# First full version of the fused perceiver layer: streamed cross-attention, causal self-attention and top-2 expert FFN in raw engine programs with hand-placed SBUF and semaphores

A Trainium2 kernel in raw Bass, reviewed for correctness before it was run.

## The reference

~~~python
import numpy as np
import jax
import jax.numpy as jnp
def _softmax(x, axis=-1):
    return jax.nn.softmax(x, axis=axis)
def _gelu(x):
    return jax.nn.gelu(x, approximate=True)
def _silu(x):
    return jax.nn.silu(x)
def _sigmoid(x):
    return jax.nn.sigmoid(x)
def _layernorm(x, axis=-1, eps=1e-05):
    m = jnp.mean(x, axis=axis, keepdims=True)
    v = jnp.var(x, axis=axis, keepdims=True)
    return (x - m) / jnp.sqrt(v + eps)
def _scatter_add(tgt, idx, src, axis=0):
    return tgt.at[idx].add(src)
def _segment_sum(src, seg, n):
    return jax.ops.segment_sum(src, seg, n)
kernel_name = 'mk_perceiver_d1_seqx_r2_c8b27d'
def setup_inputs(seed: int=0):
    np.random.seed(seed)
    _w = jnp.asarray
    def _rec_inputs():
        import jax
        import jax.numpy as jnp
        _rk = jax.random.key(seed)
        x = 7.22e-05 + 1 * jax.random.normal(jax.random.fold_in(_rk, 1), (1, 512, 512), jnp.float32)
        _lenS = 512 - jax.random.randint(jax.random.fold_in(_rk, 7), (1,), 0, max(1, 512 // 4) + 1, jnp.int32)
        _lenS2 = 8192 - jax.random.randint(jax.random.fold_in(_rk, 8), (1,), 0, max(1, 8192 // 4) + 1, jnp.int32)
        _ctx_1024P = jax.random.normal(jax.random.fold_in(_rk, 11), (1, 16, 512), jnp.float32)
        _ctx_1024c = jax.random.dirichlet(jax.random.fold_in(_rk, 511), 0.3 * jnp.ones((16,), jnp.float32), (1, 8192))
        _ctx_1024t = jnp.einsum('bsk,bkd->bsd', _ctx_1024c, _ctx_1024P)
        _ctx_1024t = _ctx_1024t * jax.lax.rsqrt(jnp.mean(jnp.square(_ctx_1024t)) + 1e-12) * 0.953939
        ctx_1024 = 4.13588e-05 + 0.999923 * (_ctx_1024t + 0.3 * jax.random.normal(jax.random.fold_in(_rk, 611), (1, 8192, 512), jnp.float32))
        fside_BxSxS2_0 = -1.47943e-05 + 1.00017 * jax.random.normal(jax.random.fold_in(_rk, 12), (1, 512, 8192), jnp.float32)
        return (x, ctx_1024, fside_BxSxS2_0)
    x, ctx_1024, fside_BxSxS2_0 = _rec_inputs()
    def _L0_xattn_setup():
        import jax, jax.numpy as jnp
        import numpy as np
        D = 512
        key = jax.random.key(seed)
        ks = jax.random.split(key, 13)
        B, S, d = (4, 1024, D)
        inp = {'q_in': jax.random.normal(ks[0], (B, S, d), jnp.float32), 'k_in': jax.random.normal(ks[1], (B, S, d), jnp.float32), 'v_in': jax.random.normal(ks[2], (B, S, d), jnp.float32), 'phi_risk': jax.random.normal(ks[3], (B, S, S), jnp.float32), 'phi_prio': jax.random.normal(ks[4], (B, S, S), jnp.float32), 'phi_impl': jax.random.normal(ks[5], (B, S, S), jnp.float32), 'Wq': jax.random.normal(ks[6], (d, d), jnp.float32) / np.sqrt(d), 'bq': jax.random.normal(ks[7], (d,), jnp.float32) * 0.01, 'Wk': jax.random.normal(ks[8], (d, d), jnp.float32) / np.sqrt(d), 'bk': jax.random.normal(ks[9], (d,), jnp.float32) * 0.01, 'Wv': jax.random.normal(ks[10], (d, d), jnp.float32) / np.sqrt(d), 'bv': jax.random.normal(ks[11], (d,), jnp.float32) * 0.01, 'beta_risk': jnp.float32(0.1), 'beta_prio': jnp.float32(0.1), 'beta_impl': jnp.float32(0.1)}
        return inp
    _L0_xattn_all = _L0_xattn_setup()
    _L0_xattn_in = {k: v for k, v in _L0_xattn_all.items() if k in ('Wq', 'bq', 'Wk', 'bk', 'Wv', 'bv', 'beta_risk', 'beta_prio', 'beta_impl')}
    del _L0_xattn_all
    def _L0_attn_setup():
        import jax, jax.numpy as jnp
        import numpy as np
        import math
        DIM = 512
        ATTN_DIM = 512
        B, S = (2, 2048)
        key = jax.random.key(seed)
        k1, k2, k3 = jax.random.split(key, 3)
        x = jax.random.normal(k1, (B, S, DIM), dtype=jnp.float32)
        W_qkv = jax.random.normal(k2, (3 * ATTN_DIM, DIM), dtype=jnp.float32) * (1.0 / math.sqrt(DIM))
        b_qkv = jax.random.normal(k3, (3 * ATTN_DIM,), dtype=jnp.float32) * 0.01
        return {'x': x, 'W_qkv': W_qkv, 'b_qkv': b_qkv}
    _L0_attn_all = _L0_attn_setup()
    _L0_attn_in = {k: v for k, v in _L0_attn_all.items() if k in ('W_qkv', 'b_qkv')}
    del _L0_attn_all
    def _L0_ffn_setup():
        import jax, jax.numpy as jnp
        import numpy as np
        HIDDEN_SIZE = 512
        NUM_EXPERTS = 8
        MOE_INTERMEDIATE_SIZE = 704
        NUM_EXPERTS_PER_TOK = 2
        SHARED_EXPERT_INTERMEDIATE_SIZE = 1408
        B, T = (2, 512)
        W_SCALE = 0.02
        key = jax.random.key(seed)
        ks = jax.random.split(key, 8)
        H, E, I, SI = (HIDDEN_SIZE, NUM_EXPERTS, MOE_INTERMEDIATE_SIZE, SHARED_EXPERT_INTERMEDIATE_SIZE)
        return {'x': jax.random.normal(ks[0], (B, T, H), jnp.float32), 'gate_w': jax.random.normal(ks[1], (E, H), jnp.float32) * W_SCALE, 'experts_gate_up': jax.random.normal(ks[2], (E, 2 * I, H), jnp.float32) * W_SCALE, 'experts_down': jax.random.normal(ks[3], (E, H, I), jnp.float32) * W_SCALE, 'shared_gate_w': jax.random.normal(ks[4], (SI, H), jnp.float32) * W_SCALE, 'shared_up_w': jax.random.normal(ks[5], (SI, H), jnp.float32) * W_SCALE, 'shared_down_w': jax.random.normal(ks[6], (H, SI), jnp.float32) * W_SCALE, 'shared_expert_gate_w': jax.random.normal(ks[7], (1, H), jnp.float32) * W_SCALE}
    _L0_ffn_all = _L0_ffn_setup()
    _L0_ffn_in = {k: v for k, v in _L0_ffn_all.items() if k in ('gate_w', 'experts_gate_up', 'experts_down', 'shared_gate_w', 'shared_up_w', 'shared_down_w', 'shared_expert_gate_w')}
    del _L0_ffn_all
    return {'x': x, 'ctx_1024': ctx_1024, 'fside_BxSxS2_0': fside_BxSxS2_0, 'L0_xattn_Wq': _L0_xattn_in['Wq'], 'L0_xattn_bq': _L0_xattn_in['bq'], 'L0_xattn_Wk': _L0_xattn_in['Wk'], 'L0_xattn_bk': _L0_xattn_in['bk'], 'L0_xattn_Wv': _L0_xattn_in['Wv'], 'L0_xattn_bv': _L0_xattn_in['bv'], 'L0_xattn_beta_risk': _L0_xattn_in['beta_risk'], 'L0_xattn_beta_prio': _L0_xattn_in['beta_prio'], 'L0_xattn_beta_impl': _L0_xattn_in['beta_impl'], 'L0_attn_W_qkv': _L0_attn_in['W_qkv'], 'L0_attn_b_qkv': _L0_attn_in['b_qkv'], 'L0_ffn_gate_w': _L0_ffn_in['gate_w'], 'L0_ffn_experts_gate_up': _L0_ffn_in['experts_gate_up'], 'L0_ffn_experts_down': _L0_ffn_in['experts_down'], 'L0_ffn_shared_gate_w': _L0_ffn_in['shared_gate_w'], 'L0_ffn_shared_up_w': _L0_ffn_in['shared_up_w'], 'L0_ffn_shared_down_w': _L0_ffn_in['shared_down_w'], 'L0_ffn_shared_expert_gate_w': _L0_ffn_in['shared_expert_gate_w']}
def reference(x, ctx_1024, fside_BxSxS2_0, L0_xattn_Wq, L0_xattn_bq, L0_xattn_Wk, L0_xattn_bk, L0_xattn_Wv, L0_xattn_bv, L0_xattn_beta_risk, L0_xattn_beta_prio, L0_xattn_beta_impl, L0_attn_W_qkv, L0_attn_b_qkv, L0_ffn_gate_w, L0_ffn_experts_gate_up, L0_ffn_experts_down, L0_ffn_shared_gate_w, L0_ffn_shared_up_w, L0_ffn_shared_down_w, L0_ffn_shared_expert_gate_w):
    import jax
    import jax.numpy as jnp
    def _L0_xattn_ref(q_in, k_in, v_in, phi_risk, phi_prio, phi_impl, Wq, bq, Wk, bk, Wv, bv, beta_risk, beta_prio, beta_impl):
        import jax, jax.numpy as jnp
        import numpy as np
        D = 512
        d = q_in.shape[-1]
        scale = jnp.asarray(d, q_in.dtype) ** (-0.5)
        Q = q_in @ Wq.T + bq
        K = k_in @ Wk.T + bk
        V = v_in @ Wv.T + bv
        att = jnp.einsum('bsd,btd->bst', Q, K) * scale
        att = att + beta_risk * phi_risk + beta_prio * phi_prio - beta_impl * phi_impl
        w = jax.nn.softmax(att, axis=-1)
        return jnp.einsum('bst,btd->bsd', w, V)
    def _L0_attn_ref(x, W_qkv, b_qkv):
        import jax, jax.numpy as jnp
        import numpy as np
        import math
        DIM = 512
        ATTN_DIM = 512
        B, S = (2, 2048)
        b, s, d = x.shape
        qkv = jnp.einsum('bsd,ed->bse', x, W_qkv) + b_qkv
        q, k, v = jnp.split(qkv, 3, axis=-1)
        score = jnp.einsum('bqd,bkd->bqk', q, k)
        causal = jnp.tril(jnp.ones((s, s), dtype=bool))
        score = jnp.where(causal, score, -jnp.inf)
        attn = jax.nn.softmax(score / math.sqrt(ATTN_DIM), axis=-1)
        y = jnp.einsum('bqk,bkd->bqd', attn, v)
        return y
    def _L0_ffn_ref(x, gate_w, experts_gate_up, experts_down, shared_gate_w, shared_up_w, shared_down_w, shared_expert_gate_w):
        import jax, jax.numpy as jnp
        import numpy as np
        HIDDEN_SIZE = 512
        NUM_EXPERTS = 8
        MOE_INTERMEDIATE_SIZE = 704
        NUM_EXPERTS_PER_TOK = 2
        SHARED_EXPERT_INTERMEDIATE_SIZE = 1408
        B, T = (2, 512)
        W_SCALE = 0.02
        Bx, Tx, H = x.shape
        E = gate_w.shape[0]
        I = experts_down.shape[2]
        x_flat = x.reshape(Bx * Tx, H)
        logits = x_flat @ gate_w.T
        scores = jax.nn.softmax(logits, axis=-1)
        _, topk_ids = jax.lax.top_k(scores, NUM_EXPERTS_PER_TOK)
        in_topk = jax.nn.one_hot(topk_ids, E, dtype=x.dtype).sum(axis=1)
        w = scores * in_topk
        gu = jnp.einsum('nh,eih->nei', x_flat, experts_gate_up)
        g, u = (gu[..., :I], gu[..., I:])
        h = jax.nn.silu(g) * u
        expert_out = jnp.einsum('nei,ehi->neh', h, experts_down)
        out = jnp.einsum('neh,ne->nh', expert_out, w)
        shared = jax.nn.silu(x_flat @ shared_gate_w.T) * (x_flat @ shared_up_w.T) @ shared_down_w.T
        shared_weight = jax.nn.sigmoid(x_flat @ shared_expert_gate_w.T)
        out = out + shared_weight * shared
        return out.reshape(Bx, Tx, H)
    x = x + _L0_xattn_ref(_layernorm(x, axis=-1), ctx_1024, ctx_1024, fside_BxSxS2_0, fside_BxSxS2_0, fside_BxSxS2_0, L0_xattn_Wq, L0_xattn_bq, L0_xattn_Wk, L0_xattn_bk, L0_xattn_Wv, L0_xattn_bv, L0_xattn_beta_risk, L0_xattn_beta_prio, L0_xattn_beta_impl)
    x = x + _L0_attn_ref(_layernorm(x, axis=-1), L0_attn_W_qkv, L0_attn_b_qkv)
    x = x + _L0_ffn_ref(_layernorm(x, axis=-1), L0_ffn_gate_w, L0_ffn_experts_gate_up, L0_ffn_experts_down, L0_ffn_shared_gate_w, L0_ffn_shared_up_w, L0_ffn_shared_down_w, L0_ffn_shared_expert_gate_w)
    return x
_drawn_inputs = setup_inputs
def setup_inputs(seed=0):
    import zlib
    import numpy as np
    out = dict(_drawn_inputs(seed))
    spreads = {}
    factors = {'fside_BxSxS2_0': 8.0,
     'L0_xattn_bq': 8.0,
     'L0_xattn_bk': 64.0,
     'L0_xattn_bv': 5.258,
     'L0_attn_b_qkv': 7.116,
     'L0_ffn_gate_w': 4.688,
     'L0_ffn_experts_gate_up': 3.941,
     'L0_ffn_experts_down': 3.93,
     'L0_ffn_shared_expert_gate_w': 55.206,
     'L0_ffn_shared_gate_w': 3.16,
     'L0_ffn_shared_up_w': 3.115,
     'L0_ffn_shared_down_w': 3.096}
    for name, (base, spread) in spreads.items():
        noise = np.random.default_rng([zlib.crc32(name.encode()), seed]).standard_normal(out[name].shape)
        drawn = base * np.exp(spread * noise) if base else spread * noise
        out[name] = jnp.asarray(drawn.astype(out[name].dtype))
    for name, factor in factors.items():
        out[name] = (out[name] * factor).astype(out[name].dtype)
    return out
~~~

## The kernel

A first version; none has passed the check yet.

The kernel computes the whole layer in one launch. Cross-attention folds Wk into the queries, keeps all 64 score tiles in SBUF, takes an exact maximum, then streams the context again for the weighted sum and applies Wv once. Large products use float32r high and low parts in three terms to keep near-fp32 accuracy. The FFN streams 55 weight tiles in five groups of eleven, scales the hidden activations by the routing weight and accumulates every tile in four PSUM banks that are first opened with zero matmuls.

~~~python
from contextlib import ExitStack
import concourse.bass as bass
from concourse import mybir
F32 = mybir.dt.float32
F32R = mybir.dt.float32r
ALU = mybir.AluOpType
ACT = mybir.ActivationFunctionType
AX_X = mybir.AxisListType.X
P = 128
D = 512
S = 512
T = 8192
KC = D // P
ST = S // P
CT = T // P
U = 4
E = 8
NI = 704
GROUPS = E // 2 + 1
GT = 2 * NI // P
MIX = NI // P
WB = 3 * (E // 2) + 1
EPS = 1e-5
SCALE = float(D) ** -0.5
NEG = -1.0e30
WB_BANKS = (4, 6, 7)
HL = 3
SB = 4
CREDIT = 3
def perceiver_layer(nc, x_in, stream1, ctx_in, wq_in, wk_in, wv_in, wqkv_in, gate_in, ffn_in,
                    cols_in, bv_in, bqkv_in, betas_in, out):
    with ExitStack() as scope:
        KB = 1024
        base = 16512
        def at(name, shape, dt, kb):
            return nc.alloc_sbuf_tensor_at(name, shape, dt, offset=base + int(kb * KB))
        def sem(name):
            return scope.enter_context(nc.semaphore(name))
        x = at("x", [P, ST, D], F32, 0)
        ident = at("ident", [P, P], F32, 8)
        ones = at("ones", [P, P], F32, 8.5)
        causal = at("causal", [P, P], F32, 9)
        lower = at("lower", [P, E * E], F32, 9.5)
        gate = at("gate", [P, KC, E + 1], F32, 9.75)
        cols = at("cols", [P, 20], F32, 10)
        stats = at("stats", [P, ST, 6], F32, 10.125)
        mv = at("mv", [P, ST, 2], F32, 10.25)
        std = at("std", [P, ST], F32, 10.3125)
        rstd = at("rstd", [P, ST], F32, 10.34375)
        beta = at("beta", [P, 1], F32, 10.375)
        mcol = at("mcol", [P, ST], F32, 10.40625)
        nbias = at("nbias", [P, ST], F32, 10.4375)
        rowsum = at("rowsum", [P, ST], F32, 10.46875)
        rinv = at("rinv", [P, ST], F32, 10.5)
        betas = at("betas", [P, 3], F32, 10.53125)
        lg = at("lg", [P, ST, E + 1], F32, 10.5625)
        ex = at("ex", [P, ST, E + 1], F32, 10.75)
        wn = at("wn", [P, ST, E + 1], F32, 11)
        rank = at("rank", [P, ST, E], F32, 11.25)
        qk_hi = at("qk_hi", [P, KC, S], F32R, 12)
        qk_lo = at("qk_lo", [P, KC, S], F32R, 20)
        runmax = at("runmax", [P, S], F32, 28)
        shift = at("shift", [P, S], F32, 30)
        ring1 = at("ring1", [P, U, 2, D], F32, 32)
        ring2 = at("ring2", [P, U, D], F32, 48)
        c_hi = at("c_hi", [P, 2, D], F32R, 56)
        c_lo = at("c_lo", [P, 2, D], F32R, 60)
        p32 = at("p32", [P, 2, S], F32, 64)
        p_hi = at("p_hi", [P, 2, S], F32R, 68)
        p_lo = at("p_lo", [P, 2, S], F32R, 72)
        att = at("att", [P, CT, S], F32, 76)
        expsum = at("expsum", [P, S], F32, 204)
        qb = at("qb", [P, S], F32, 204)
        zero16 = at("zero16", [P, P], mybir.dt.bfloat16, 206)
        wq = at("wq", [P, KC, D], F32, 116)
        wk = at("wk", [P, KC, D], F32, 124)
        ln_a = at("ln_a", [P, ST, D], F32, 132)
        lnT_a = at("lnT_a", [P, KC, S], F32, 140)
        qT_a = at("qT_a", [P, KC, S], F32, 148)
        qk32 = at("qk32", [P, KC, S], F32, 156)
        bkb = at("bkb", [P, KC, P], F32, 164)
        shift_t = at("shift_t", [P, S], F32, 32)
        diag = at("diag", [P, ST, P], F32, 34)
        bv_b = at("bv_b", [P, D], F32, 170)
        wv = at("wv", [P, KC, D], F32, 76)
        wqkv = at("wqkv", [P, KC, 3 * D], F32, 84)
        rsum_b = at("rsum_b", [P, S], F32, 28)
        ln = at("ln", [P, ST, D], F32, 174)
        lnT = at("lnT", [P, KC, S], F32, 182)
        cT = at("cT", [P, KC, S], F32, 190)
        qT = at("qT", [P, KC, S], F32, 12)
        kT = at("kT", [P, KC, S], F32, 20)
        v = at("v", [P, ST, D], F32, 32)
        probs = at("probs", [P, ST, S], F32, 40)
        pT = at("pT", [P, ST, S], F32, 48)
        bqkv_b = at("bqkv_b", [P, D], F32, 198)
        raw = at("raw", [P, GT, 3, D], F32, 108)
        w_hi = at("w_hi", [P, HL, 3, D], F32R, 12)
        w_lo = at("w_lo", [P, HL, 3, D], F32R, 30)
        gated = at("gated", [P, 2, S], F32, 48)
        hid32 = at("hid32", [P, 2, S], F32, 52)
        h_hi = at("h_hi", [P, 2, S], F32R, 56)
        h_lo = at("h_lo", [P, 2, S], F32R, 60)
        ln3T = at("ln3T", [P, KC, S], F32, 64)
        l_hi = at("l_hi", [P, KC, S], F32R, 182)
        l_lo = at("l_lo", [P, KC, S], F32R, 190)
        wb = at("wb", [P, WB, S], F32, 76)
        wT = at("wT", [P, S], F32, 102)
        sel = at("sel", [P, WB, P], F32, 198)
        cmp_gt = at("cmp_gt", [P, ST, E * E], F32, 72)
        cmp_ge = at("cmp_ge", [P, ST, E * E], F32, 73)
        ps = scope.enter_context(nc.psum_tensor("ps", [P, 8, 512], F32))
        x_loaded, wqk_loaded, small_loaded = sem("x_loaded"), sem("wqk_loaded"), sem("small_loaded")
        wv_loaded, wqkv_loaded, bqkv_loaded, out_stored = sem("wv_loaded"), sem("wqkv_loaded"), sem("bqkv_loaded"), sem("out_stored")
        ring1_full = [sem(f"ring1_full{s}") for s in range(U)]
        ring2_full = [sem(f"ring2_full{s}") for s in range(U)]
        raw_full = [sem(f"raw_full{s}") for s in range(GT)]
        pool_step, dve_step = sem("pool_step"), sem("dve_step")
        consts_ready = sem("consts_ready")
        var_ready, std_ready, ln_ready = sem("var_ready"), sem("std_ready"), sem("ln_ready")
        lnT_psum, lnT_ready = sem("lnT_psum"), sem("lnT_ready")
        q_psum, q_ready, qk_psum, qk_ready = sem("q_psum"), sem("q_ready"), sem("qk_psum"), sem("qk_ready")
        bkb_ready, qb_psum = sem("bkb_ready"), sem("qb_psum")
        hi1_ready, lo1_ready, s_psum = sem("hi1_ready"), sem("lo1_ready"), sem("s_psum")
        att_ready, max_done = sem("att_ready"), sem("max_done")
        maxT_psum, diag_ready, maxb_psum, shift_ready = sem("maxT_psum"), sem("diag_ready"), sem("maxb_psum"), sem("shift_ready")
        shifted, exp_done, p_hi_ready, p_lo_ready, summed = sem("shifted"), sem("exp_done"), sem("p_hi_ready"), sem("p_lo_ready"), sem("summed")
        hi2_ready, lo2_ready, pv_done = sem("hi2_ready"), sem("lo2_ready"), sem("pv_done")
        sum_psum, cT_ready, o_psum, x_ready = sem("sum_psum"), sem("cT_ready"), sem("o_psum"), sem("x_ready")
        qkv_psum, qk2_ready, v_ready = sem("qkv_psum"), sem("qk2_ready"), sem("v_ready")
        sc_psum, nbias_ready, probs_ready, pT_psum, pT_ready, y_psum = sem("sc_psum"), sem("nbias_ready"), sem("probs_ready"), sem("pT_psum"), sem("pT_ready"), sem("y_psum")
        split3_ready, logit_psum, logit_ready, gexp_ready, wn_ready = sem("split3_ready"), sem("logit_psum"), sem("logit_ready"), sem("gexp_ready"), sem("wn_ready")
        wT_psum, wT_ready, wb_psum, wb_even, wb_odd = sem("wT_psum"), sem("wT_ready"), sem("wb_psum"), sem("wb_even"), sem("wb_odd")
        whi_ready, wlo_ready, g_psum, u_psum = sem("whi_ready"), sem("wlo_ready"), sem("g_psum"), sem("u_psum")
        silu_done, prod_done, hid_done, hhi_ready, h_ready, down_done = sem("silu_done"), sem("prod_done"), sem("hid_done"), sem("hhi_ready"), sem("h_ready"), sem("down_done")
        y_ready = sem("y_ready")
        def split_reuse(j):
            return 2 if j < 2 else 5 if j == 2 else HL
        def pair_reuse(j):
            return 1 if j == 0 else 3 if j == 1 else 2
        block = scope.enter_context(nc.Block())
        @block.sync
        def _(sp):
            sp.dma_start(x[:, :, :], x_in.rearrange("(t p) d -> p t d", p=P)).then_inc(x_loaded, 16)
            sp.dma_start(wq[:, :, :], wq_in).then_inc(wqk_loaded, 16)
            sp.dma_start(wk[:, :, :], wk_in).then_inc(wqk_loaded, 16)
            for s in range(U):
                sp.dma_start(ring1[:, s, :, :], stream1[s]).then_inc(ring1_full[s], 16)
            with sp.Fori(1, CT // U) as g:
                for s in range(U):
                    sp.wait_ge(att_ready, g * U + (s - U + 1 + SB))
                    sp.dma_start(ring1[:, s, :, :], stream1[g * U + s]).then_inc(ring1_full[s], 16)
            for s in range(U):
                sp.dma_start(ring2[:, s, :], ctx_in[s]).then_inc(ring2_full[s], 16)
            with sp.Fori(1, CT // U) as g:
                for s in range(U):
                    sp.wait_ge(lo2_ready, g * U + (s - U + 1))
                    sp.dma_start(ring2[:, s, :], ctx_in[g * U + s]).then_inc(ring2_full[s], 16)
            sp.wait_ge(exp_done, 16)
            sp.dma_start(wv[:, :, :], wv_in).then_inc(wv_loaded, 16)
            sp.dma_start(wqkv[:, :, :], wqkv_in).then_inc(wqkv_loaded, 16)
            for j in range(GT):
                sp.wait_ge(exp_done, 19 + 3 * j)
                sp.dma_start(raw[:, j, :, :], ffn_in[j]).then_inc(raw_full[j], 16)
            with sp.Fori(1, GROUPS) as g:
                for j in range(GT):
                    sp.wait_ge(wlo_ready, g * GT + (j - GT + 1))
                    sp.dma_start(raw[:, j, :, :], ffn_in[g * GT + j]).then_inc(raw_full[j], 16)
            for st in range(ST):
                sp.wait_ge(y_ready, st + 1)
                sp.dma_start(out[st * P:(st + 1) * P, :], x[:, st, :]).then_inc(out_stored, 16)
            sp.wait_ge(out_stored, 16 * ST)
        @block.gpsimd
        def _(pool):
            steps = [0]
            def step(ins):
                steps[0] += 1
                ins.then_inc(pool_step, 1)
                pool.wait_ge(pool_step, steps[0])
            step(pool.memset(ident[:, :], 0.0))
            step(pool.affine_select(out=ident[:, :], in_=ident[:, :], compare_op=ALU.not_equal, fill=1.0,
                                    base=0, pattern=[[-1, P]], channel_multiplier=1))
            step(pool.memset(ones[:, :], 1.0))
            step(pool.memset(causal[:, :], 0.0))
            step(pool.affine_select(out=causal[:, :], in_=causal[:, :], compare_op=ALU.is_ge, fill=NEG,
                                    base=0, pattern=[[-1, P]], channel_multiplier=1))
            step(pool.memset(lower[:, :], 1.0))
            low = lower[:, :].rearrange("p (e j) -> p e j", j=E)
            pool.affine_select(out=low, in_=low, compare_op=ALU.is_gt, fill=0.0,
                               base=0, pattern=[[1, E], [-1, E]], channel_multiplier=0).then_inc(consts_ready, 1)
            with pool.Fori(0, CT // U) as g:
                for s in range(U):
                    pool.wait_ge(hi1_ready, g * U + (s + 1))
                    pool.tensor_tensor(c_lo[:, s % 2, :], ring1[:, s, 0, :], c_hi[:, s % 2, :].bitcast(F32),
                                       ALU.subtract).then_inc(lo1_ready, 1)
            pool.wait_ge(shift_ready, 1)
            with pool.Fori(0, CT // U) as g:
                rows = att[:, bass.ds(g * U, U), :]
                pool.tensor_tensor(rows, rows, shift[:, :].unsqueeze(1).to_broadcast([P, U, S]),
                                   ALU.add).then_inc(shifted, 1)
            with pool.Fori(0, GROUPS) as g:
                for j in range(GT):
                    pool.wait_ge(whi_ready, g * GT + (j + 1))
                    pool.tensor_tensor(w_lo[:, j % HL, :, :], raw[:, j, :, :], w_hi[:, j % HL, :, :].bitcast(F32),
                                       ALU.subtract).then_inc(wlo_ready, 1)
        @block.scalar
        def _(act):
            act.dma_start(cols[:, 0:16], cols_in).then_inc(small_loaded, 16)
            act.dma_start(betas[:, :], betas_in.to_broadcast([P, 3])).then_inc(small_loaded, 16)
            act.dma_start(gate[:, :, :], gate_in).then_inc(small_loaded, 16)
            act.dma_start(bv_b[:, :], bv_in.to_broadcast([P, D])).then_inc(small_loaded, 16)
            def root(n):
                act.wait_ge(var_ready, n)
                act.activation(std[:, :], mv[:, :, 1], ACT.Sqrt).then_inc(std_ready, 1)
            def evacuate_lnT(n, to, bank):
                for k in range(KC):
                    act.wait_ge(lnT_psum, (n - 1) * KC + k + 1)
                    act.activation(to[:, k, :], ps[:, bank + k, :], ACT.Copy).then_inc(lnT_ready, 1)
            root(1)
            evacuate_lnT(1, lnT_a, 4)
            act.wait_ge(small_loaded, 64)
            for e in range(KC):
                act.wait_ge(q_psum, e + 1)
                act.activation(qT_a[:, e, :], ps[:, e, :], ACT.Identity, bias=cols[:, e:e + 1]).then_inc(q_ready, 1)
            with act.Fori(0, CT // U) as g:
                for s in range(U):
                    act.wait_ge(s_psum, g * U + (s + 1))
                    act.wait_ge(ring1_full[s], g * 16 + 16)
                    act.activation(c_hi[:, s % 2, :], ring1[:, s, 0, :], ACT.Copy).then_inc(hi1_ready, 1)
            act.wait_ge(s_psum, CT + 2)
            with act.Fori(0, CT // U) as g:
                for s in range(U):
                    act.wait_ge(pv_done, g * U + (s + 1))
                    act.wait_ge(ring2_full[s], g * 16 + 16)
                    act.activation(c_hi[:, s % 2, :], ring2[:, s, :], ACT.Copy).then_inc(hi2_ready, 1)
                    if s == 0:
                        act.wait_ge(shifted, g + 1)
                    act.wait_ge(summed, g * U + (s + 1))
                    act.activation(p32[:, s % 2, :], att[:, g * U + s, :], ACT.Exp).then_inc(exp_done, 1)
                    act.wait_ge(exp_done, g * U + (s + 1))
                    act.activation(p_hi[:, s % 2, :], p32[:, s % 2, :], ACT.Copy).then_inc(p_hi_ready, 1)
            act.wait_ge(sum_psum, 1)
            act.dma_start(bqkv_b[:, :], bqkv_in.to_broadcast([P, D])).then_inc(bqkv_loaded, 16)
            root(2)
            evacuate_lnT(2, lnT, 4)
            for j in range(2 * KC):
                act.wait_ge(qkv_psum, j + 1)
                to = (qT if j < KC else kT)[:, j % KC, :]
                act.activation(to, ps[:, j, :], ACT.Identity, bias=cols[:, 8 + j:9 + j]).then_inc(qk2_ready, 1)
            for i in range(ST):
                w = (i + 1) * P
                act.wait_ge(nbias_ready, i + 1)
                act.activation(probs[:, i, 0:w], ps[:, 4 + i, 0:w], ACT.Exp, bias=nbias[:, i:i + 1], scale=SCALE,
                               accum_out=rowsum[:, i:i + 1]).then_inc(probs_ready, 1)
                act.wait_ge(pT_psum, i + 1)
                act.activation(pT[:, i, 0:w], ps[:, i, 0:w], ACT.Copy).then_inc(pT_ready, 1)
            def high_parts(g, j):
                act.wait_ge(down_done, g * GT + (j - split_reuse(j) + 1 + CREDIT))
                act.wait_ge(raw_full[j], g * 16 + 16)
                act.activation(w_hi[:, j % HL, :, :], raw[:, j, :, :], ACT.Copy).then_inc(whi_ready, 1)
            def silu(g, j):
                act.wait_ge(g_psum, g * GT + (j + 1))
                act.wait_ge(prod_done, g * GT + (j - pair_reuse(j) + 1 + CREDIT))
                act.activation(gated[:, j % 2, :], ps[:, j % 2, :], ACT.Silu).then_inc(silu_done, 1)
            def group(g, last):
                for j in range(GT):
                    if j + 1 < GT:
                        high_parts(g, j + 1)
                    elif not last:
                        high_parts(g + 1, 0)
                    silu(g, j)
            root(3)
            act.wait_ge(y_psum, ST)
            high_parts(0, 0)
            evacuate_lnT(3, ln3T, 0)
            act.wait_ge(logit_ready, 1)
            act.activation(ex[:, :, 0:E], lg[:, :, 0:E], ACT.Exp).then_inc(gexp_ready, 1)
            act.activation(ex[:, :, E], lg[:, :, E], ACT.Exp, scale=-1.0).then_inc(gexp_ready, 1)
            for m in range(0, WB, 2):
                act.wait_ge(wb_psum, m + 1)
                act.activation(wb[:, m, :], ps[:, WB_BANKS[m % 3], :], ACT.Copy).then_inc(wb_even, 1)
            with act.Fori(0, GROUPS - 1) as g:
                group(g, False)
            group(GROUPS - 1, True)
        @block.tensor
        def _(pe):
            pe.sem_inc(s_psum, 2)
            pe.sem_inc(pv_done, 2)
            pe.sem_inc(down_done, CREDIT)
            def turn_ln(n, src, bank):
                for k in range(KC):
                    for st in range(ST):
                        if k == 0:
                            pe.wait_ge(ln_ready, (n - 1) * ST + st + 1)
                        mm = pe.transpose(ps[:, bank + k, st * P:(st + 1) * P], src[:, st, k * P:(k + 1) * P],
                                          ident[:, :])
                    mm.then_inc(lnT_psum, 1)
            def product(bank, width, lhs, rhs, terms):
                for k in range(terms):
                    mm = pe.matmul(ps[:, bank, 0:width], lhs(k), rhs(k), start=(k == 0), stop=(k == terms - 1))
                return mm
            def open_sums():
                for b in range(4, 8):
                    for q in range(4):
                        pe.matmul(ps[:, b, q * P:(q + 1) * P], zero16[:, :], zero16[:, :], start=(q == 0), stop=False,
                                  skip_group_check=True)
            pe.wait_ge(consts_ready, 1)
            turn_ln(1, ln_a, 4)
            pe.wait_ge(lnT_ready, KC)
            pe.wait_ge(wqk_loaded, 32)
            for e in range(KC):
                product(e, S, lambda k: wq[:, k, e * P:(e + 1) * P], lambda k: lnT_a[:, k, :], KC).then_inc(q_psum, 1)
            pe.wait_ge(q_ready, KC)
            for d in range(KC):
                product(4 + d, S, lambda k: wk[:, k, d * P:(d + 1) * P], lambda k: qT_a[:, k, :], KC).then_inc(qk_psum, 1)
            pe.wait_ge(bkb_ready, 1)
            product(3, S, lambda k: bkb[:, k, :], lambda k: qT_a[:, k, :], KC).then_inc(qb_psum, 1)
            pe.wait_ge(qk_ready, KC + 1)
            with pe.Fori(0, CT // U) as g:
                for s in range(U):
                    pe.wait_ge(hi1_ready, g * U + (s + 1))
                    pe.wait_ge(att_ready, g * U + (s + 1))
                    for k in range(KC):
                        hi = c_hi[:, s % 2, k * P:(k + 1) * P]
                        pe.matmul(ps[:, s, :], hi, qk_hi[:, k, :], start=(k == 0), stop=False)
                        pe.matmul(ps[:, s, :], hi, qk_lo[:, k, :], start=False, stop=False)
                    pe.wait_ge(lo1_ready, g * U + (s + 1))
                    for k in range(KC):
                        mm = pe.matmul(ps[:, s, :], c_lo[:, s % 2, k * P:(k + 1) * P], qk_hi[:, k, :],
                                       start=False, stop=(k == KC - 1))
                    mm.then_inc(s_psum, 1)
            pe.wait_ge(max_done, CT + 1)
            for q in range(ST):
                mm = pe.transpose(ps[:, 0, q * P:(q + 1) * P], runmax[:, q * P:(q + 1) * P], ident[:, :])
            mm.then_inc(maxT_psum, 1)
            pe.wait_ge(diag_ready, 1)
            for q in range(ST):
                mm = pe.matmul(ps[:, 1, q * P:(q + 1) * P], ones[:, :], diag[:, q, :], start=True, stop=True)
            mm.then_inc(maxb_psum, 1)
            open_sums()
            with pe.Fori(0, CT // U) as g:
                for s in range(U):
                    pe.wait_ge(hi2_ready, g * U + (s + 1))
                    pe.wait_ge(p_hi_ready, g * U + (s + 1))
                    for d in range(KC):
                        pe.matmul(ps[:, 4 + d, :], c_hi[:, s % 2, d * P:(d + 1) * P], p_hi[:, s % 2, :],
                                  start=False, stop=False, skip_group_check=True)
                    pe.wait_ge(lo2_ready, g * U + (s + 1))
                    for d in range(KC):
                        pe.matmul(ps[:, 4 + d, :], c_lo[:, s % 2, d * P:(d + 1) * P], p_hi[:, s % 2, :],
                                  start=False, stop=False, skip_group_check=True)
                    pe.wait_ge(p_lo_ready, g * U + (s + 1))
                    for d in range(KC):
                        mm = pe.matmul(ps[:, 4 + d, :], c_hi[:, s % 2, d * P:(d + 1) * P], p_lo[:, s % 2, :],
                                       start=False, stop=False, skip_group_check=True)
                    mm.then_inc(pv_done, 1)
            pe.wait_ge(summed, CT + 2)
            pe.matmul(ps[:, 0, :], ones[:, :], expsum[:, :], start=True, stop=True).then_inc(sum_psum, 1)
            pe.wait_ge(wv_loaded, 16)
            pe.wait_ge(cT_ready, KC)
            for st in range(ST):
                product(st, D, lambda k: cT[:, k, st * P:(st + 1) * P], lambda k: wv[:, k, :], KC).then_inc(o_psum, 1)
            turn_ln(2, ln, 4)
            pe.wait_ge(lnT_ready, 2 * KC)
            pe.wait_ge(wqkv_loaded, 16)
            for j in range(2 * KC):
                product(j, S, lambda k: wqkv[:, k, j * P:(j + 1) * P], lambda k: lnT[:, k, :], KC).then_inc(qkv_psum, 1)
            for st in range(ST):
                pe.wait_ge(qk2_ready, st + 1)
                product(st, D, lambda k: lnT[:, k, st * P:(st + 1) * P], lambda k: wqkv[:, k, 2 * D:3 * D],
                        KC).then_inc(qkv_psum, 1)
            pe.wait_ge(qk2_ready, 2 * KC)
            for i in range(ST):
                w = (i + 1) * P
                product(4 + i, w, lambda k: qT[:, k, i * P:(i + 1) * P], lambda k: kT[:, k, 0:w], KC).then_inc(sc_psum, 1)
            for i in range(ST):
                pe.wait_ge(probs_ready, i + 1)
                pe.wait_ge(v_ready, i + 1)
                for k in range(i + 1):
                    mm = pe.transpose(ps[:, i, k * P:(k + 1) * P], probs[:, i, k * P:(k + 1) * P], ident[:, :])
                mm.then_inc(pT_psum, 1)
                pe.wait_ge(pT_ready, i + 1)
                product(4 + i, D, lambda k: pT[:, i, k * P:(k + 1) * P], lambda k: v[:, k, :], i + 1).then_inc(y_psum, 1)
            turn_ln(3, ln, 0)
            pe.wait_ge(lnT_ready, 3 * KC)
            for st in range(ST):
                for k in range(KC):
                    mm = pe.matmul(ps[:, 4, 16 * st:16 * st + E + 1], ln3T[:, k, st * P:(st + 1) * P], gate[:, k, :],
                                   start=(k == 0), stop=(k == KC - 1))
            mm.then_inc(logit_psum, 1)
            def up(g, j):
                n = g * GT
                pe.wait_ge(whi_ready, n + (j + 1))
                pe.wait_ge(wlo_ready, n + (j + 1))
                pe.wait_ge(prod_done, n + (j - pair_reuse(j) + 1 + CREDIT))
                for part, bank, done in ((0, j % 2, g_psum), (1, 2 + j % 2, u_psum)):
                    for k in range(KC):
                        hi, lo = (w[:, j % HL, part, k * P:(k + 1) * P] for w in (w_hi, w_lo))
                        pe.matmul(ps[:, bank, :], hi, l_hi[:, k, :], start=(k == 0), stop=False)
                        pe.matmul(ps[:, bank, :], hi, l_lo[:, k, :], start=False, stop=False)
                        mm = pe.matmul(ps[:, bank, :], lo, l_hi[:, k, :], start=False, stop=(k == KC - 1))
                    mm.then_inc(done, 1)
            def down(g, j):
                pe.wait_ge(h_ready, g * GT + (j + 1))
                for st in range(ST):
                    hi, lo = (h[:, j % 2, st * P:(st + 1) * P] for h in (h_hi, h_lo))
                    for a, b in ((hi, w_hi), (hi, w_lo), (lo, w_hi)):
                        mm = pe.matmul(ps[:, 4 + st, :], a, b[:, j % HL, 2, :], start=False, stop=False,
                                       skip_group_check=True)
                mm.then_inc(down_done, 1)
            pe.wait_ge(split3_ready, KC)
            up(0, 0)
            pe.wait_ge(wn_ready, 1)
            for st in range(ST):
                mm = pe.matmul(ps[0:E + 1, 5, st * P:(st + 1) * P], wn[:, st, :], ident[:, :], start=True, stop=True)
            mm.then_inc(wT_psum, 1)
            pe.wait_ge(wT_ready, 1)
            for m in range(WB):
                if m >= 3:
                    pe.wait_ge(*((wb_odd, (m - 3) // 2 + 1) if m % 2 == 0 else (wb_even, (m - 3) // 2 + 1)))
                pe.matmul(ps[:, WB_BANKS[m % 3], :], sel[0:E + 1, m, :], wT[0:E + 1, :], start=True,
                          stop=True).then_inc(wb_psum, 1)
            pe.wait_ge(wb_even, (WB + 1) // 2)
            pe.wait_ge(wb_odd, WB // 2)
            open_sums()
            def group(g, last):
                for j in range(GT):
                    if j + 1 < GT:
                        up(g, j + 1)
                    elif not last:
                        up(g + 1, 0)
                    down(g, j)
            with pe.Fori(0, GROUPS - 1) as g:
                group(g, False)
            group(GROUPS - 1, True)
        @block.vector
        def _(dve):
            steps = [0]
            def step(ins):
                steps[0] += 1
                ins.then_inc(dve_step, 1)
                dve.wait_ge(dve_step, steps[0])
            def layernorm(n, to):
                for st in range(ST):
                    ins = dve.bn_stats(stats[:, st, :], x[:, st, :])
                step(ins)
                for st in range(ST):
                    ins = dve.bn_aggr(mv[:, st, :], stats[:, st, :])
                step(ins)
                dve.tensor_scalar(mv[:, :, 1], mv[:, :, 1], EPS, None, ALU.add).then_inc(var_ready, 1)
                dve.wait_ge(std_ready, n)
                step(dve.reciprocal(rstd[:, :], std[:, :]))
                for st in range(ST):
                    dve.tensor_scalar(to[:, st, :], x[:, st, :], mv[:, st, 0:1], rstd[:, st:st + 1],
                                      ALU.subtract, ALU.mult).then_inc(ln_ready, 1)
            dve.sem_inc(att_ready, SB)
            dve.sem_inc(summed, 2)
            dve.sem_inc(prod_done, CREDIT)
            dve.wait_ge(x_loaded, 16)
            layernorm(1, ln_a)
            dve.wait_ge(consts_ready, 1)
            dve.wait_ge(small_loaded, 64)
            for k in range(KC):
                ins = dve.tensor_scalar(bkb[:, k, :], ones[:, :], cols[:, 4 + k:5 + k], None, ALU.mult)
            ins.then_inc(bkb_ready, 1)
            dve.wait_ge(ln_ready, ST)
            for st in range(ST):
                ins = dve.tensor_tensor(x[:, st, :], x[:, st, :], bv_b[:, :], ALU.add)
            step(ins)
            step(dve.tensor_tensor(beta[:, :], betas[:, 0:1], betas[:, 1:2], ALU.add))
            step(dve.tensor_tensor(beta[:, :], beta[:, :], betas[:, 2:3], ALU.subtract))
            dve.memset(zero16[:, :], 0.0)
            dve.memset(runmax[:, :], -3.0e38).then_inc(max_done, 1)
            for d in range(KC):
                dve.wait_ge(qk_psum, d + 1)
                step(dve.tensor_scalar(qk32[:, d, :], ps[:, 4 + d, :], SCALE, None, ALU.mult))
                step(dve.tensor_copy(qk_hi[:, d, :], qk32[:, d, :]))
                dve.tensor_tensor(qk_lo[:, d, :], qk32[:, d, :], qk_hi[:, d, :].bitcast(F32),
                                  ALU.subtract).then_inc(qk_ready, 1)
            dve.wait_ge(qb_psum, 1)
            dve.tensor_scalar(qb[:, :], ps[:, 3, :], SCALE, None, ALU.mult).then_inc(qk_ready, 1)
            with dve.Fori(0, CT // U) as g:
                for s in range(U):
                    dve.wait_ge(s_psum, g * U + (s + 1 + 2))
                    dve.scalar_tensor_tensor(out=att[:, g * U + s, :], in0=ring1[:, s, 1, :], scalar=beta[:, 0:1],
                                             in1=ps[:, s, :], op0=ALU.mult, op1=ALU.add).then_inc(att_ready, 1)
                    dve.wait_ge(att_ready, g * U + (s + 1 + SB))
                    dve.wait_ge(max_done, g * U + (s + 1))
                    dve.tensor_tensor(runmax[:, :], runmax[:, :], att[:, g * U + s, :], ALU.max).then_inc(max_done, 1)
            dve.wait_ge(maxT_psum, 1)
            step(dve.tensor_reduce(mcol[:, :], ps[:, 0, :].rearrange("p (q c) -> p q c", q=ST), AX_X, ALU.max))
            for q in range(ST):
                ins = dve.tensor_scalar(diag[:, q, :], ident[:, :], mcol[:, q:q + 1], None, ALU.mult)
            ins.then_inc(diag_ready, 1)
            dve.wait_ge(maxb_psum, 1)
            step(dve.tensor_tensor(shift_t[:, :], ps[:, 1, :], qb[:, :], ALU.add))
            dve.tensor_tensor(shift[:, :], qb[:, :], shift_t[:, :], ALU.subtract).then_inc(shift_ready, 1)
            dve.wait_ge(shift_ready, 1)
            step(dve.memset(expsum[:, :], 0.0))
            with dve.Fori(0, CT // U) as g:
                for s in range(U):
                    dve.wait_ge(hi2_ready, g * U + (s + 1))
                    dve.tensor_tensor(c_lo[:, s % 2, :], ring2[:, s, :], c_hi[:, s % 2, :].bitcast(F32),
                                      ALU.subtract).then_inc(lo2_ready, 1)
                    dve.wait_ge(p_hi_ready, g * U + (s + 1))
                    dve.tensor_tensor(p_lo[:, s % 2, :], p32[:, s % 2, :], p_hi[:, s % 2, :].bitcast(F32),
                                      ALU.subtract).then_inc(p_lo_ready, 1)
                    dve.wait_ge(summed, g * U + (s + 2))
                    dve.tensor_tensor(expsum[:, :], expsum[:, :], p32[:, s % 2, :], ALU.add).then_inc(summed, 1)
            dve.wait_ge(sum_psum, 1)
            step(dve.reciprocal(rsum_b[:, :], ps[:, 0, :]))
            for k in range(KC):
                dve.tensor_tensor(cT[:, k, :], ps[:, 4 + k, :], rsum_b[:, :], ALU.mult).then_inc(cT_ready, 1)
            for st in range(ST):
                dve.wait_ge(o_psum, st + 1)
                ins = dve.tensor_tensor(x[:, st, :], x[:, st, :], ps[:, st, :], ALU.add)
            step(ins)
            layernorm(2, ln)
            dve.wait_ge(bqkv_loaded, 16)
            for st in range(ST):
                dve.wait_ge(qkv_psum, 2 * KC + st + 1)
                dve.tensor_tensor(v[:, st, :], ps[:, st, :], bqkv_b[:, :], ALU.add).then_inc(v_ready, 1)
            for i in range(ST):
                w = (i + 1) * P
                dve.wait_ge(sc_psum, i + 1)
                step(dve.tensor_tensor(ps[:, 4 + i, i * P:w], ps[:, 4 + i, i * P:w], causal[:, :], ALU.add))
                step(dve.tensor_reduce(mcol[:, i:i + 1], ps[:, 4 + i, 0:w], AX_X, ALU.max))
                dve.tensor_scalar(nbias[:, i:i + 1], mcol[:, i:i + 1], -SCALE, None, ALU.mult).then_inc(nbias_ready, 1)
            for i in range(ST):
                dve.wait_ge(probs_ready, i + 1)
                step(dve.reciprocal(rinv[:, i:i + 1], rowsum[:, i:i + 1]))
                dve.wait_ge(y_psum, i + 1)
                step(dve.scalar_tensor_tensor(out=x[:, i, :], in0=ps[:, 4 + i, :], scalar=rinv[:, i:i + 1],
                                              in1=x[:, i, :], op0=ALU.mult, op1=ALU.add))
            layernorm(3, ln)
            for k in range(KC):
                dve.wait_ge(lnT_ready, 2 * KC + k + 1)
                step(dve.tensor_copy(l_hi[:, k, :], ln3T[:, k, :]))
                dve.tensor_tensor(l_lo[:, k, :], ln3T[:, k, :], l_hi[:, k, :].bitcast(F32),
                                  ALU.subtract).then_inc(split3_ready, 1)
            dve.wait_ge(logit_psum, 1)
            step(dve.tensor_copy(lg[:, :, :], ps[:, 4, 0:16 * ST].rearrange("p (t c) -> p t c", c=16)[:, :, 0:E + 1]))
            le = lg[:, :, 0:E]
            step(dve.tensor_reduce(mcol[:, :], le, AX_X, ALU.max))
            step(dve.tensor_tensor(le, le, mcol[:, :].unsqueeze(2).to_broadcast([P, ST, E]), ALU.subtract))
            dve.sem_inc(logit_ready, 1)
            other = le.unsqueeze(2).to_broadcast([P, ST, E, E])
            own = le.unsqueeze(3).to_broadcast([P, ST, E, E])
            gt = cmp_gt[:, :, :].rearrange("p t (e j) -> p t e j", j=E)
            ge = cmp_ge[:, :, :].rearrange("p t (e j) -> p t e j", j=E)
            dve.tensor_tensor(gt, other, own, ALU.is_gt)
            step(dve.tensor_tensor(ge, other, own, ALU.is_ge))
            step(dve.tensor_tensor(cmp_ge[:, :, :], cmp_ge[:, :, :],
                                   lower[:, :].unsqueeze(1).to_broadcast([P, ST, E * E]), ALU.mult))
            step(dve.tensor_tensor(cmp_gt[:, :, :], cmp_gt[:, :, :], cmp_ge[:, :, :], ALU.max))
            step(dve.tensor_reduce(rank[:, :, :], gt, AX_X, ALU.add))
            dve.wait_ge(gexp_ready, 2)
            step(dve.tensor_reduce(rowsum[:, :], ex[:, :, 0:E], AX_X, ALU.add))
            step(dve.reciprocal(rinv[:, :], rowsum[:, :]))
            dve.tensor_scalar(ex[:, :, E], ex[:, :, E], 1.0, None, ALU.add)
            step(dve.scalar_tensor_tensor(out=wn[:, :, 0:E], in0=rank[:, :, :], scalar=2.0, in1=ex[:, :, 0:E],
                                          op0=ALU.is_lt, op1=ALU.mult))
            dve.reciprocal(wn[:, :, E], ex[:, :, E])
            step(dve.tensor_tensor(wn[:, :, 0:E], wn[:, :, 0:E], rinv[:, :].unsqueeze(2).to_broadcast([P, ST, E]),
                                   ALU.mult))
            dve.sem_inc(wn_ready, 1)
            unit = ident[0:E + 1, 0:E + 1]
            pairs = sel[0:E + 1, 0:WB - 1, :].rearrange("p (g a) c -> p g a c", a=3)
            for par in range(2):
                col = unit[:, par:E:2].unsqueeze(2)
                dve.tensor_copy(pairs[:, :, 2 * par, :], col.to_broadcast([E + 1, E // 2, P]))
                ins = dve.tensor_copy(pairs[:, :, 1, par * 64:par * 64 + 64], col.to_broadcast([E + 1, E // 2, 64]))
            step(dve.tensor_copy(sel[0:E + 1, WB - 1, :], unit[:, E:E + 1].to_broadcast([E + 1, P])))
            dve.wait_ge(wT_psum, 1)
            dve.tensor_copy(wT[0:E + 1, :], ps[0:E + 1, 5, :]).then_inc(wT_ready, 1)
            for m in range(1, WB, 2):
                dve.wait_ge(wb_psum, m + 1)
                dve.tensor_copy(wb[:, m, :], ps[:, WB_BANKS[m % 3], :]).then_inc(wb_odd, 1)
            dve.wait_ge(wb_even, (WB + 1) // 2)
            dve.wait_ge(wb_odd, WB // 2)
            def hidden(g, j, weight):
                n = g * GT
                dve.wait_ge(silu_done, n + (j + 1))
                dve.wait_ge(u_psum, n + (j + 1))
                dve.wait_ge(down_done, n + (j - pair_reuse(j) + 1 + CREDIT))
                dve.tensor_tensor(hid32[:, j % 2, :], gated[:, j % 2, :], ps[:, 2 + j % 2, :],
                                  ALU.mult).then_inc(prod_done, 1)
                dve.wait_ge(prod_done, n + (j + 1 + CREDIT))
                dve.tensor_tensor(hid32[:, j % 2, :], hid32[:, j % 2, :], weight, ALU.mult).then_inc(hid_done, 1)
                dve.wait_ge(hid_done, n + (j + 1))
                dve.tensor_copy(h_hi[:, j % 2, :], hid32[:, j % 2, :]).then_inc(hhi_ready, 1)
                dve.wait_ge(hhi_ready, n + (j + 1))
                dve.tensor_tensor(h_lo[:, j % 2, :], hid32[:, j % 2, :], h_hi[:, j % 2, :].bitcast(F32),
                                  ALU.subtract).then_inc(h_ready, 1)
            with dve.Fori(0, GROUPS - 1) as g:
                for j in range(GT):
                    kind = 0 if j < MIX else 1 if j == MIX else 2
                    hidden(g, j, wb[:, g * 3 + kind, :])
            for j in range(GT):
                hidden(GROUPS - 1, j, wb[:, WB - 1, :])
            dve.wait_ge(down_done, GROUPS * GT + CREDIT)
            for st in range(ST):
                dve.tensor_tensor(x[:, st, :], x[:, st, :], ps[:, 4 + st, :], ALU.add).then_inc(y_ready, 1)
def kernel(x, ctx_1024, fside_BxSxS2_0, L0_xattn_Wq, L0_xattn_bq, L0_xattn_Wk, L0_xattn_bk, L0_xattn_Wv, L0_xattn_bv,
           L0_xattn_beta_risk, L0_xattn_beta_prio, L0_xattn_beta_impl, L0_attn_W_qkv, L0_attn_b_qkv, L0_ffn_gate_w,
           L0_ffn_experts_gate_up, L0_ffn_experts_down, L0_ffn_shared_gate_w, L0_ffn_shared_up_w,
           L0_ffn_shared_down_w, L0_ffn_shared_expert_gate_w):
    import numpy as np
    import concourse.bacc as bacc
    from concourse.bass_utils import run_bass_kernel_spmd
    def rows(w):
        w = np.asarray(w)
        return w.reshape(w.shape[0] // P, P, w.shape[1]).transpose(1, 0, 2)
    def columns(b):
        return np.asarray(b).reshape(-1, P).T
    ctx = np.asarray(ctx_1024)[0].reshape(CT, P, KC, P)
    fside = np.asarray(fside_BxSxS2_0)[0]
    stream1 = np.stack([ctx.transpose(0, 3, 2, 1).reshape(CT, P, D), fside.T.reshape(CT, P, S)], axis=2)
    gu = np.asarray(L0_ffn_experts_gate_up)
    gate_rows = np.concatenate([gu[:, :NI].reshape(-1, D), np.asarray(L0_ffn_shared_gate_w)])
    up_rows = np.concatenate([gu[:, NI:].reshape(-1, D), np.asarray(L0_ffn_shared_up_w)])
    down_rows = np.concatenate([np.asarray(L0_ffn_experts_down).transpose(0, 2, 1).reshape(-1, D),
                                np.asarray(L0_ffn_shared_down_w).T])
    tiles = GROUPS * GT
    def turned(w):
        return w.reshape(tiles, P, KC, P).transpose(0, 3, 2, 1).reshape(tiles, P, D)
    b_qkv = np.asarray(L0_attn_b_qkv)
    given = {
        "x_in": np.asarray(x)[0],
        "stream1": stream1,
        "ctx_in": ctx.reshape(CT, P, D),
        "wq_in": rows(np.asarray(L0_xattn_Wq).T),
        "wk_in": rows(L0_xattn_Wk),
        "wv_in": rows(np.asarray(L0_xattn_Wv).T),
        "wqkv_in": rows(np.asarray(L0_attn_W_qkv).T),
        "gate_in": rows(np.concatenate([np.asarray(L0_ffn_gate_w), np.asarray(L0_ffn_shared_expert_gate_w)]).T),
        "ffn_in": np.stack([turned(gate_rows), turned(up_rows), down_rows.reshape(tiles, P, D)], axis=2),
        "cols_in": np.concatenate([columns(L0_xattn_bq), columns(L0_xattn_bk), columns(b_qkv[:2 * D])], axis=1),
        "bv_in": np.asarray(L0_xattn_bv).reshape(1, D),
        "bqkv_in": b_qkv[2 * D:].reshape(1, D),
        "betas_in": np.stack([np.asarray(L0_xattn_beta_risk), np.asarray(L0_xattn_beta_prio),
                              np.asarray(L0_xattn_beta_impl)]).reshape(1, 3),
    }
    given = {name: np.ascontiguousarray(a) for name, a in given.items()}
    nc = bacc.Bacc("TRN2", target_bir_lowering=False, num_devices=1)
    args = {name: nc.dram_tensor(name, a.shape, mybir.dt.from_np(a.dtype), kind="ExternalInput").ap()
            for name, a in given.items()}
    result = nc.dram_tensor("result", (S, D), F32, kind="ExternalOutput").ap()
    perceiver_layer(nc, out=result, **args)
    r = run_bass_kernel_spmd(nc, [given], core_ids=[0])
    return r.results[0]["result"].reshape(1, S, D)
~~~

## The check

The check is the build for the chip, then a run in the instruction-level simulator with its race detector on. The run must end, and the outputs must be finite and agree with the reference within bounds. The ways it can end:

A. it passes
B. a data race: two accesses to the same memory (SBUF, PSUM or DRAM) that nothing orders, a PSUM bank conflict among them
C. a semaphore race: a wait that different increments can meet, or an increment or clear that is not ordered with a wait and can change what the wait sees
D. deadlock or hang: instructions wait on each other for ever, whether the build finds the cycle, the simulator stops, or the run times out
E. NaN or inf turns up in an output or on the way
F. wrong values: finite, but they differ from the reference by more than the check allows
G. a read of memory that was never written or still holds another tile's data, or an access out of bounds
H. the build refuses the kernel: no space, an operand or instruction that the hardware rules do not allow, or a check of the builder such as low-precision accumulation
I. the chip stops the program with an error

## The review, before the run

**SBUF aliases.** `att` covers 76–204 KB.
- The phase-one tensors inside it (`wq` to `bv_b`) have all been read before the first `att` write, because DVE waits on `qb_psum`.
- `wv` and `wqkv` cover tiles 0–15 and wait for `exp_done` 16. `raw[j]` covers tiles 16+3j to 18+3j and waits for 19+3j. Both are exact.
- `raw` ends at 174, where `ln` begins.
- `sel` ends at 204.5 over the dead `expsum`. `zero16` at 206 survives for the second `open_sums`.
- `w_hi` and `w_lo` over `qT`, `kT`, `v` and `probs` are gated by `act.wait_ge(y_psum, ST)`, and Pool inherits that through `whi_ready`.
- `expsum` over `qb` is closed by DVE's own wait on `shift_ready`.

**Score loop.** For tile i:
- ACT needs `s_psum` i+1 with a seed of 2, so tile i-2 has released `c_hi` and `c_lo`.
- PE needs `att_ready` i+1 with a seed of 4, so bank s was read for tile i-4.
- SP uses the same count for `ring1`.
- DVE waits for i+3, which is its own tile.
- `max_done` ends at 65, as PE expects.

**Weighted-sum loop.** `pv_done` and `summed` are seeded with 2. ACT waits for i+1 on both, so the `p32`, `p_hi` and `c_hi` slots are free. DVE's i+2 on `summed` orders the running sum. `ring2` reuse waits on the `lo2_ready` count of tile i-4. No wait depends on a later step.

**FFN loop.** Slots restart at every group, and 11 is a multiple of neither 2 nor 3.
- Weight slots: j=0 follows j=9 and j=1 follows j=10 (distance 2), j=2 follows j=8 (5), all others 3. `split_reuse` matches.
- Pair slots: j=0 follows j=10 (1), j=1 follows j=9 (3), all others 2. `pair_reuse` matches.
- At the boundary, ACT's `high_parts(g + 1, 0)` needs down(g,9). PE issues that before `up(g + 1, 0)`, and its silu is already issued. `up(g + 1, 0)` then needs product(g,10), whose silu follows on ACT. No cycle.
- The final `down_done` is 55+3, as DVE waits.

**PSUM.**
- Every bank change has a reader's semaphore before the next PE write, among them `qk_ready` 5, `cT_ready`, `v_ready`, `pT_ready`, `ln_ready`, and `wb_even`/`wb_odd` with the right parity counts (7 and 6).
- `open_sums` starts only q=0. The Trainium skill's PSUM page says a first-matmul flag clears the bits of the whole bank, so the next three quarters overwrite with zero. Later matmuls accumulate.
- The logit groups share bank 4 one after another on separate columns, which is safe.
- No DVE instruction takes two PSUM inputs.

**Semaphores.** Seeds come from the same engine as the later increments. Semaphores shared by several DMAs are awaited only at the full total (`small_loaded` 64, `wqk_loaded` 32). Ring semaphores have one DMA in flight.

**Layout and maths.**
- The transposed context, `turned`, `rows` and the mixed 64/64 weight tile at j=5 all index correctly.
- `lower` keeps j<e, so ties match `top_k`.
- Dropping the key bias from the scores is exact under softmax, and `bv` may be added directly because the weights sum to one.
- The score tail is masked with -1e30, and only written blocks of `probs` and `pT` are read.
- Three-term splitting leaves an error far below any sensible bound.

**Least trusted.** `act.activation(ex[:, :, E], lg[:, :, E], ACT.Exp, scale=-1.0)`. The gate weight has standard deviation about 1.1, so over 512 normalised features the logit spreads by about 25. Overflow needs a logit below about -88, or 3.5 deviations. Over 512 rows that is roughly one chance in ten. Even then the reciprocal gives the right 0, so only a check on intermediates would object.

A smaller doubt is the many DVE runs where only the last instruction signals, such as `zero16` before `runmax`. They rely on in-order completion.

A 0.69, B 0.07, C 0.04, D 0.03, E 0.04, F 0.05, G 0.01, H 0.06, I 0.01

Forecast: A

## The result

The version passed the check.

## Why

The pass covers the build, the race detector and the values together. No earlier try and no run with a part left out is shown. What each wait prevents is therefore read from the code, and the variants below are not run.

**Weight slots across FFN groups.** Eleven tiles use slot `j % HL` and the count restarts at every group. Tile j=0 takes slot 0, last used by j=9 of the group before, two tiles back. `return 2 if j < 2 else 5 if j == 2 else HL` makes ACT wait for `down_done` at 11g + 0 - 2 + 1 + 3, which is down(g-1, 9). A uniform distance of 3 would wait only for down(g-1, 8). ACT could then overwrite slot 0 of `w_hi` while PE still reads it.

**Pair slots.** Tile j=0 follows j=10 of the group before, one tile back, and `pair_reuse` returns 1. The `prod_done` wait is then for product(g-1, 10), the last reader of bank 2, which itself follows silu(g-1, 10), the last reader of bank 0. A distance of 2 would stop at product(g-1, 9) and let PE write bank 0 or 2 under ACT or DVE.

**No cycle at the boundary.** In PE's program down(g, 9) stands before `up(g + 1, 0)`. In ACT's program `high_parts(g + 1, 0)` stands before silu(g, 10). ACT waits for down(g, 9), which needs no ACT work later than silu(g, 9), issued a step earlier. PE then waits in `up(g + 1, 0)` for product(g, 10), whose inputs come from silu(g, 10) and from up(g, 10), already issued. Each engine waits for work that stands earlier in another program or whose own needs are met.

**Open accumulators.** Banks 4 to 7 hold sums over 64 tiles, then over 55. `start=(q == 0)` clears each bank's bits once, and the other three quarters overwrite with zero. Without that start, the second `open_sums` could add to the routing broadcasts left in banks 4, 6 and 7 and the transposed weights left in bank 5. The second opening follows the waits for 7 on `wb_even` and 6 on `wb_odd`, so the broadcasts have been read. Bank 5 was read before `wT_ready`.

**Weights over live scores.** `raw[j]` covers score tiles 16+3j to 18+3j. `sp.wait_ge(exp_done, 19 + 3 * j)` is the count after the last of them. One less would let the load overwrite a tile that ACT may not yet have read.

**Score-loop slots.** ACT waits for `s_psum` i+1 with a seed of 2, so tile i-2 has finished with `c_hi` and `c_lo`. A seed of 3 would free a slot one tile early. The `ring1` reload waits only on `att_ready`. That also covers the reads by ACT and Pool, because `att` of a tile needs its `s_psum`, which needs `lo1_ready`.

**Bare increments.** `dve.sem_inc(wn_ready, 1)` is not attached to a producer. The `step` before it waits for DVE's own last write to `wn`; the `reciprocal` into `wn[:, :, E]` just ahead of that write has no wait of its own and rests on in-order completion.

**Numbers.** `qb` enters only `shift_t` and, with it, `shift`. Each query's shift is common to all its exponentials and to their sum, so it cancels. The three-term products keep the dropped low-by-low part small.

**Not settled.** The check lists inf "on the way" as a failure, but it does not say that every intermediate is watched, so whether `exp(-logit)` overflowed on these inputs is not settled; the reciprocal would give 0 in that case. The margin to the bounds and the gap between second and third expert logits are not shown. Nor does the result isolate the DVE runs in which only the last instruction signals; they rest on in-order completion.

## On a chip

The Trainium skill's page "ScalarE: Activation LUTs" gives measured errors for the chip's tables, up to 165 ULP for exp. How closely float32r splitting and the simulator's matmul rounding match the chip rests on nothing shown. A near tie in the top-2 choice could then fall the other way.

## The review in hindsight

The forecast was right. The deciding step was the FFN slot arithmetic: the review listed each predecessor across the group boundary, matched it to `split_reuse` and `pair_reuse`, and then walked the boundary in program order on ACT and PE. The exact check of `exp_done` 19+3j against the `raw` addresses closed another place where a count could have been one off.

One reading is incomplete. "Dropping the key bias from the scores is exact under softmax" does not mention that the code still computes the bias product in `qb` and uses it in `dve.tensor_tensor(shift[:, :], qb[:, :], shift_t[:, :], ALU.subtract)`. Following that line would have shown that `shift` is the negated maximum up to rounding and cancels in the quotient. The conclusion stands, but the path was not traced.

The review also credits `qb_psum` for every phase-one tensor under `att`. `bv_b` and `qk32` are read by DVE itself, ahead of the loop, so for them it is the `step` after the `bv_b` adds, and `qk_ready` followed by `s_psum` for `qk32`, that matter.

The doubt about `scale=-1.0` was sized with numbers and given its consequence. The pass does not confirm it, and whether it removes it depends on whether the check watches intermediates, which is not shown.

## What to carry to other kernels

When slot numbering restarts at every group and the number of tiles per group is not a multiple of the slot count, list the previous user of each slot across the group boundary and put real numbers into the wait, because a uniform distance equal to the slot count is wrong there. Then walk the boundary in each engine's program order to look for a cycle. For sums held open in PSUM over many tiles, find the one matmul that clears each bank, check that it writes every quadrant the sums use, and find the semaphore showing that the bank's last reader is done; the Trainium skill's page on PSUM says a wrong clear gives wrong numbers and no error.
